# A change to a kernel

A Trainium2 kernel in raw Bass. Each change is traced through the code before it is run; then its result is given, and at the end why.

## The inputs

From the reference program:

~~~python
kernel_name = 'mk_flamingo_gated_d1_seqx_r4_15d10f'
~~~

The reference program's inputs, by name, type and shape:

~~~text
x: float32 [8, 100, 1024]
ctx_4096: float32 [8, 361, 1024]
g_xattn: float32 [1]
g_ffn: float32 [1]
L0_xattn_Wq: float32 [1024, 4096]
L0_xattn_Wk: float32 [1024, 1024]
L0_xattn_Wv: float32 [1024, 1024]
L0_xattn_Wo: float32 [4096, 1024]
L0_xattn_q_norm_w: float32 [128]
L0_xattn_k_norm_w: float32 [128]
L0_ffn_router_w: float32 [8, 1024]
L0_ffn_router_b: float32 [8]
L0_ffn_A: float32 [8, 16, 1024]
L0_ffn_Bm: float32 [8, 1024, 16]
~~~

## The kernel

This version passes the check below. Parts that the changes do not touch are left out, as marked.

~~~python
from contextlib import ExitStack
import numpy as np
import concourse.bass as bass
from concourse import mybir
F32 = mybir.dt.float32
F32R = mybir.dt.float32r
U32 = mybir.dt.uint32
ACT = mybir.ActivationFunctionType
ALU = mybir.AluOpType
AX = mybir.AxisListType
P = 128
B = 8
NQ = 100
# ... lines 14 to 19 left out
H = 32
G = 8
R = H // G
# ... lines 23 to 27 left out
QW = R * NQ
KW = GH * HD
TB = B // 2
# ... lines 31 to 43 left out
P1, P2, P6, P5, P7, P3, P4 = range(7)
# ... lines 45 to 89 left out
W_PLAIN = (P1, P2, P4, P3)
W_SUMS = (P6, P5, P7, P4)
W_RANK = {o: n for n, o in enumerate(W_SUMS)}
_q, _p = POS[NT, Q[0]], POS[NT - 1, P1]
# ... lines 94 to 97 left out
W_LOAD = {(NT - 3, P5): 0, (NT - 3, P3): 1, (NT - 2, P5): 2, (NT - 2, P3): 3}
X0 = 2
UNITS = G * B
AHEAD = 9
QB = 2 * R
LAST_Q = UNITS - AHEAD
OUT0 = LAST_Q
PARTS = 7
GQ = G // 2
CHUNKS = ([(P1, c) for c in range(GQ)] + [(P7, c) for c in range(GQ)] + [(o, c) for c in range(GQ) for o in (P5, P6)] +
# ... lines 108 to 120 stand in the diff
for _t in range(B // 2):
    for _i, _a in enumerate((0, 2, 3, 4, 5)):
        FFN_AT.setdefault(4 * _t + _a, []).append((_i, _t))
def cols(t):
    return min(P, ROWS_M - t * P)
def build(nc, x, ctxT, Wq, Wkv, Wo, AR, BmT, vecs, rows, out):
    with ExitStack() as ctx:
        def sem(name):
            return ctx.enter_context(nc.semaphore(name))
        def sb(name, shape, dt=F32):
            return ctx.enter_context(nc.sbuf_tensor(name, shape, dt))
        xnT_d = nc.dram_tensor("xnT_d", [P, C, B * NQ], F32).ap()
        xh_d = nc.dram_tensor("xh_d", [P, 2, TB, C, NQ], F32).ap()
        xl_d = nc.dram_tensor("xl_d", [P, 2, TB, C, NQ], F32).ap()
        kT_d = nc.dram_tensor("kT_d", [P, G, 2, 2 * ROWS_M], F32).ap()
        v_d = nc.dram_tensor("v_d", [2 * ROWS_M, G, 2, HD], F32).ap()
# ... lines 137 to 142 stand in the diff
        wqk = sb("wqk", [P, 1])
        rowc = sb("rowc", [P, 2 + 2 * E])
        gates_t = sb("gates_t", [P, 2])
        cffn = sb("cffn", [P, 1])
        rq = sb("rq", [P, G, B * R])
# ... lines 148 to 151 left out
        ms = sb("ms", [P, B * R])
# ... lines 153 to 162 left out
        def at(name, offset, shape, dt=F32):
            return nc.alloc_sbuf_tensor_at(name, shape, dt, offset=base + offset)
        KB = 1024
        HI, LO, AOP = 0, 56 * KB, 112 * KB
        RAW = AOP + 16 * KB
        TMP = RAW + 16 * KB
# ... lines 169 to 186 left out
        sq = at("sq", HI + 51200, [P, 2, TW])
        xT_lo = at("xT_lo", LO, [P, 2, TB, C, NQ], F32R)
        pr = at("pr", LO + 25600, [P, 2, R, NK])
        pT_hi = at("pT_hi", LO + 40352, [P, KT, QW], F32R)
        pT_lo = at("pT_lo", LO + 46752, [P, KT, QW], F32R)
        ao = at("ao", LO + 53152, [P, 2, QW])
        q_hi = at("q_hi", AOP, [P, 2, QW], F32R)
        q_lo = at("q_lo", AOP + 3200, [P, 2, QW], F32R)
# ... lines 195 to 200 left out
        wo_raw = at("wo_raw", TMP, [P, 2, R, 512])
        at_hi = at("at_hi", HI, [P, 2, TB, QW], F32R)
        at_lo = at("at_lo", HI + 12800, [P, 2, TB, QW], F32R)
        oT_late = at("oT_late", HI + 25600, [P, C, TW])
# ... lines 205 to 215 stand in the diff
        xr = at("xr", RAW, [P, 2, D])
        ar = at("ar", AOP, [P, C, AE])
        bm = at("bm", AOP + 6400, [P, D])
        SM = TMP + 22 * KB + 512
# ... lines 220 to 293 left out
        q_done = sem("q_done")
# ... lines 295 to 298 left out
        rq_done = sem("rq_done")
# ... lines 300 to 303 left out
        q_lo_done = sem("q_lo_done")
# ... lines 305 to 315 left out
        ao_stored = [sem("ao_stored0"), sem("ao_stored1")]
        wo_in = [sem("wo_in0"), sem("wo_in1")]
        wo_hi_done = sem("wo_hi_done")
        wo_lo_done = sem("wo_lo_done")
        wo_used = sem("wo_used")
        t_in = [sem("t_in0"), sem("t_in1")]
# ... lines 322 to 327 stand in the diff
        oT_dve = sem("oT_dve")
        ffn_in = sem("ffn_in")
        xr_in = [sem("xr_in0"), sem("xr_in1")]
        t1_done = sem("t1_done")
# ... lines 332 to 356 left out
        def a_src(i):
# ... lines 358 to 363 left out
            return {P1: raw[:, 0, 0:KC, 0:n], P2: raw[:, 0, KC:C, 0:n], P4: raw[:, 1, KC:C, 0:n],
                    P6: st[:, 1, :, 0:n], P5: st[:, 0, :, 0:n], P7: st[:, 2, :, 0:n], P3: st[:, 1, :, 0:n]}[o]
        def t_src(n):
            return wr[:, (0, 3, 2, 1)[n]]
        def combined(engine, sums, copies, k):
            if k in PLAIN:
                engine.wait_ge(copies, PLAIN.index(k) + 1)
            else:
                engine.wait_ge(sums, winograd_steps(k))
        def bank_of(j):
# ... lines 374 to 376 left out
            return BK if o == P2 else CK if o in (P5, P3) else CHAIN[k % 2]
        def rows_at(k, m):
            return m * ROWS_M + k % NT * P
        def stored(u):
            return 16 * (u // 2 + 1)
        def out_bank(t):
# ... lines 383 to 392 stand in the diff
            return (t + TB) % B
        @block.sync
        def _(sp):
            def load_w(i):
# ... lines 397 to 400 left out
            def load_kv(k, m):
# ... lines 402 to 405 left out
                elif k > 2:
                    sp.wait_ge(a_lo_done, OIDX[k - 2, P4 if m else P2] + 1)
# ... lines 408 to 436 left out
            def store_x(b):
                sp.wait_ge(xt_lo_done, b + 1)
                th = b // TB
                s = x_stored[b % 2]
                sp.dma_start(xnT_d[:, :, b * NQ:(b + 1) * NQ], xTr[:, b % 2]).then_inc(s, 16)
                sp.dma_start(xh_d[:, th, b % TB], xTh[:, b % 2].bitcast(F32)).then_inc(s, 16)
                sp.dma_start(xl_d[:, th, b % TB], xTl[:, b % 2].bitcast(F32)).then_inc(s, 16)
# ... lines 444 to 495 left out
            def load_kT(u):
                g, b = u // B, u % B
                if u >= 2:
                    sp.wait_ge(s_done, 4 * (u - 2) + 4)
                r0 = b // TB * ROWS_M + b % TB * NC
                l0 = b // TB * ROWS_M + CTX_M + b % TB * NQ
                src = kT_d[:, g]
                sp.dma_start(kT[:, u % 2, :, 0:NC].bitcast(F32), src[:, :, r0:r0 + NC]).then_inc(kT_in[u % 2], 16)
                sp.dma_start(kT[:, u % 2, :, NC:NK].bitcast(F32), src[:, :, l0:l0 + NQ]).then_inc(kT_in[u % 2], 16)
            def load_vv(u):
# ... lines 506 to 510 left out
                dst = vv[:, u % 2].bitcast(F32)
                sp.dma_start(dst[0:ROWS[0], 0], v_d[r0:r0 + ROWS[0], g]).then_inc(vv_in[u % 2], 16)
                sp.dma_start(dst[0:ROWS[1], 1:3], v_d[r0 + OFF[1]:r0 + NC, g].rearrange("(t r) l d -> r t l d", t=2)
                             ).then_inc(vv_in[u % 2], 16)
                sp.dma_start(dst[0:NQ, 3], v_d[l0:l0 + NQ, g]).then_inc(vv_in[u % 2], 16)
# ... lines 516 to 554 stand in the diff
                sp.dma_start(tb[:, n % 2], Wo.rearrange("n (k c) p r d -> c r p (n k) d", k=2)[n // R, n % R]).then_inc(t_in[n % 2], 16)
            def store_t(n):
                sp.wait_ge(t_sum, 4 * n + 4)
                sp.dma_start(wt_d.rearrange("t c p r d -> c r p t d")[n // R, n % R], tb[:, n % 2]).then_inc(t_stored[n % 2], 16)
            for m in range(2):
                store_k(STEPS - 1, m)
            sp.wait_ge(k_stored, 16 * 2 * STEPS)
            for m in range(2):
                sp.wait_ge(v_stored[m], 16 * STEPS)
            load_kT(0)
# ... lines 565 to 612 stand in the diff
                    load_res(0)
                    load_res(1)
            def next_res(t):
                sp.wait_ge(x1_done, 2 * t + 2)
                load_res(t + 2)
            next_res(0)
            load_chunk(FIRST_OF[P3])
            load_chunk(FIRST_OF[P3] + 1)
            next_res(1)
            load_chunk(FIRST_OF[P3] + 2)
            store(0)
            load_chunk(FIRST_OF[P3] + 3)
# ... lines 625 to 637 left out
        def _(pool):
            pool.memset(ident[:], 0.0).then_inc(pool_consts, 1)
            pool.memset(mhalf[:], -0.5).then_inc(pool_consts, 1)
# ... lines 641 to 644 left out
            def sums(k):
# ... lines 646 to 650 left out
                if last:
                    pool.wait_ge(a_lo_done, OIDX[last, P5] + 1)
                pool.tensor_tensor(st[:, 0, :, 0:n], raw[:, 1, 0:KC], raw[:, 1, KC:C], ALU.add).then_inc(s_sum, 1)
                if last:
                    pool.wait_ge(a_lo_done, OIDX[last, P7] + 1)
                pool.tensor_tensor(st[:, 2, :, 0:n], raw[:, 0, 0:KC], raw[:, 1, 0:KC], ALU.subtract).then_inc(s_sum, 1)
            def second_sum(k):
                n = cols(k % NT)
                last = winograd_before(k)
                if last:
                    pool.wait_ge(a_lo_done, OIDX[last, P3] + 1)
                pool.wait_ge(s_sum, 4 * winograd_steps(k) - 3)
                pool.tensor_tensor(st[:, 1, :, 0:n], st[:, 0, :, 0:n], kvr[:, k % 2, 0, 0:KC, 0:n], ALU.subtract).then_inc(s_sum, 1)
            def last_sum(k):
                n = cols(k % NT)
                pool.wait_ge(a_lo_done, OIDX[k, P6] + 1)
                pool.tensor_tensor(st[:, 1, :, 0:n], kvr[:, k % 2, 0, KC:C, 0:n], st[:, 1, :, 0:n],
                                   ALU.subtract).then_inc(s_sum, 1)
            def key_rms(k, m):
                v, n = 2 * k + m, cols(k % NT)
                pool.wait_ge(ssk_done, v + 1)
                pool.tensor_tensor(msk[0:n, m], ssk[0:n, m], epst[0:n], ALU.add).then_inc(msk_done, 1)
# ... lines 673 to 675 left out
                pool.tensor_tensor(rk[0:n, m], msk[0:n, m], mhalf[0:n, 0:GH], ALU.pow).then_inc(rk_done, 1)
            def latent_rstd(b):
                pool.wait_ge(aggr_done, b + 1)
                pool.tensor_scalar(rstd[0:NQ, b, 0:1], mv[0:NQ, b, 1:2], 1.0, LN_EPS, ALU.mult, ALU.add).then_inc(var_done, 1)
                pool.wait_ge(var_done, b + 1)
                pool.tensor_tensor(rstd[0:NQ, b, 1:2], rstd[0:NQ, b, 0:1], mhalf[0:NQ, 0:1], ALU.pow).then_inc(rstd_done, 1)
            def at_product(j):
# ... lines 683 to 693 left out
                if o == P1 and k - 1 not in PLAIN:
                    second_sum(k)
                if o == P2:
                    last_sum(k)
                if o == P5 and k + 1 < STEPS and k + 1 not in PLAIN:
                    sums(k + 1)
                if o == P2 and 0 <= k - 1 - X0 < B:
                    latent_rstd(k - 1 - X0)
            for j in range(PRODUCTS + 3):
                at_product(j)
# ... lines 704 to 710 stand in the diff
                pool.tensor_scalar(pr[0:NQ, u % 2, i], pr[0:NQ, u % 2, i], rr[0:NQ, i:i + 1], None,
                                   ALU.mult).then_inc(p_done, 1)
            def weight_sum(i):
                n = i // 4
                to, a, b, minus = WT_OPS[i % 4]
                if i % 4 == 0:
                    pool.wait_ge(t_in[n % 2], 16 * (n // 2 + 1))
                elif i % 4 < 3:
# ... lines 719 to 750 stand in the diff
            pool.wait_ge(oT_act, 6)
            pool.tensor_tensor(oT_late[:, first], oT_late[:, first], oT_early[:, second], ALU.add).then_inc(mix_done, 1)
            pool.tensor_tensor(oT_early[:, second], oT_early[:, second], oT_late[:, second], ALU.add).then_inc(mix_done, 1)
            pool.wait_ge(mix_done, 2)
            pool.tensor_tensor(oT_late[:, second], oT_late[:, second], oT_late[:, first], ALU.add).then_inc(mix_done, 1)
            for t in range(B):
                if t == 2:
                    chunk_sums(FIRST_OF[P3])
                    chunk_sums(FIRST_OF[P3] + 1)
                    pool.wait_ge(oT_act, 8)
                    pool.tensor_tensor(oT_early[:, 2:4], oT_early[:, 2:4], c_tmp[:], ALU.add).then_inc(mix_done, 1)
                if t == 3:
                    chunk_sums(FIRST_OF[P3] + 2)
                    chunk_sums(FIRST_OF[P3] + 3)
                pool.wait_ge(ag2_done, t + 1)
                pool.tensor_scalar(mv2[0:NQ, t, 0:1], mv[0:NQ, t, 1:2], 1.0, LN_EPS, ALU.mult, ALU.add).then_inc(va2_done, 1)
                pool.wait_ge(va2_done, t + 1)
                pool.tensor_tensor(mv2[0:NQ, t, 1:2], mv2[0:NQ, t, 0:1], mhalf[0:NQ, 0:1], ALU.pow).then_inc(rs2_done, 1)
        @block.tensor
        def _(pe):
# ... lines 771 to 841 left out
            def query_part(n, c):
                h, th = n // 2, n % 2
                if c == 0:
                    pe.wait_ge(wq_lo_done, h + 1)
                    if h == 0:
                        pe.wait_ge(xT_in[th], 32)
# ... lines 848 to 853 left out
                if c == C - 1:
                    mm.then_inc(q_done, 1)
            def squares(n):
                g, i, th = n // QB, n // 2 % R, n % 2
# ... lines 858 to 877 left out
            def scores(u, i):
                a = 4 * u + i
                if i == 0:
                    pe.wait_ge(kT_in[u % 2], 32 * (u // 2 + 1))
                    pe.wait_ge(q_lo_done, u + 1)
# ... lines 883 to 912 left out
            def chunk_head(m, i, half=None):
                k = m % 2
                o, c = CHUNKS[m]
                if m < G:
                    pe.wait_ge(wo_lo_done, 8 * m + 2 * i + 2)
                elif i == 0:
                    pe.wait_ge(wo_lo_done, split_after(m))
                if i == c == 0 and half != 1:
                    if o == P1:
                        pe.wait_ge(ms_done, 2 * G)
                        pe.wait_ge(pT_lo_done, 4 * OUT0)
                    if o == P5:
                        pe.wait_ge(pT_lo_done, 4 * UNITS)
                        pe.wait_ge(exp_done, 4 * UNITS)
# ... lines 927 to 991 left out
            def last_slot(u):
                def x_(j):
                    part = PARTS * (u - OUT0 - 1) + j
                    chunk_head(part // 2 // R, part // 2 % R, part % 2)
# ... lines 996 to 1091 left out
        def _(act):
# ... lines 1093 to 1103 left out
            def plain_hi(h, n):
                o = W_PLAIN[n]
                if h == n == 0:
                    act.wait_ge(wr_first, 16)
                    act.activation(w_hi[:, o, 0:2], wr[:, 0, 0:2], ACT.Copy).then_inc(w_first[0], 1)
                    operand_hi(0)
                    act.wait_ge(wr_in[0], 16)
                    act.activation(w_hi[:, o, 2:KC], wr[:, 0, 2:KC], ACT.Copy).then_inc(w_plain_hi, 1)
# ... lines 1112 to 1115 left out
                act.activation(w_hi[:, o], wr[:, n], ACT.Copy).then_inc(w_plain_hi, 1)
            def weight_hi(h, n):
# ... lines 1118 to 1123 left out
                act.activation(w_hi[:, o], t_src(n), ACT.Copy).then_inc(w_hi_done, 1)
            def square_keys(k, m):
# ... lines 1126 to 1129 left out
                else:
                    act.wait_ge(prod_done, POS[k, Q[3] if k in PLAIN else P4] + 1)
# ... lines 1132 to 1144 left out
            def values_hi(k, m):
# ... lines 1146 to 1152 left out
                act.activation(vst[0:n, m, :, 0], cb[0:n, 1 + m].rearrange("p (g d) -> p g d", g=GH), ACT.Copy).then_inc(v_hi_done, 1)
            def copy_plain(k, i, o, bank, done):
# ... lines 1155 to 1160 left out
                act.activation(cb[:, i], ps[bank][:, 0:KW], ACT.Copy).then_inc(done, 1)
            def keep_p1(k):
                n = cols(k % NT)
                act.wait_ge(prod_done, POS[k, P1] + 1)
                if k >= 1:
                    act.wait_ge(kn_done, 2 * (k - 1) + 1)
                act.activation(cb[0:n, 0], ps[CHAIN[k % 2]][0:n, 0:KW], ACT.Copy).then_inc(p1_done, 1)
            def keep_u2(k):
                n = cols(k % NT)
                act.wait_ge(prod_done, POS[k, P6] + 1)
                if k >= 1:
                    act.wait_ge(v_lo_done, 2 * (k - 1) + 2)
                act.activation(cb[0:n, 1], ps[CHAIN[k % 2]][0:n, 0:KW], ACT.Copy).then_inc(u2_done, 1)
            def keep_u3(k):
                n = cols(k % NT)
                act.wait_ge(prod_done, POS[k, P7] + 1)
                if k >= 1:
                    act.wait_ge(v_lo_done, 2 * (k - 1) + 1)
                act.activation(cb[0:n, 2], ps[CHAIN[k % 2]][0:n, 0:KW], ACT.Copy).then_inc(u3_done, 1)
# ... lines 1180 to 1187 left out
            def latents_hi(b):
                act.wait_ge(xt_raw_done, b + 1)
                act.activation(xTh[:, b % 2], xTr[:, b % 2], ACT.Copy).then_inc(xt_hi_done, 1)
            def wq_split(h):
                act.wait_ge(wq_in[h % 2], 16 * (h // 2 + 1))
                if h >= 2:
                    act.wait_ge(q_done, 2 * (h - 2) + 2)
                act.activation(wq_hi[:, h % 2], wq_raw[:, h % 2], ACT.Copy).then_inc(wq_hi_done, 1)
            def load_xT(th):
                act.dma_start(xT_hi[:, th].bitcast(F32), xh_d[:, th]).then_inc(xT_in[th], 16)
                act.dma_start(xT_lo[:, th].bitcast(F32), xl_d[:, th]).then_inc(xT_in[th], 16)
# ... lines 1199 to 1203 left out
            def at_product(j):
# ... lines 1205 to 1244 left out
                if (k, o) == (STEPS - 1, P6):
                    act.wait_ge(prod_done, POS[STEPS - 1, P2] + 1)
# ... lines 1247 to 1249 left out
                if (k, o) == (STEPS - 1, P7):
                    act.wait_ge(prod_done, POS[STEPS - 1, P5] + 1)
# ... lines 1252 to 1254 left out
            def query_squares(n):
                act.wait_ge(q_done, n + 1)
# ... lines 1257 to 1262 left out
            def q_split(u):
# ... lines 1264 to 1267 left out
                act.activation(q_hi[:, u % 2], q_raw[:, u // B % 2, b], ACT.Copy).then_inc(q_hi_done, 1)
# ... lines 1269 to 1274 left out
            def p_split(u, t):
                act.wait_ge(pt_done, 4 * u + t + 1)
                act.activation(pT_hi[0:ROWS[t], t], ps[ptbank(u, t)][0:ROWS[t], 0:QW], ACT.Copy).then_inc(pT_hi_done, 1)
            def exps(u, i):
# ... lines 1279 to 1284 left out
                act.activation(pr[0:NQ, u % 2, i], ps[BS[i % 2]][0:NQ, 0:NK], ACT.Exp, bias=nm[0:NQ, i:i + 1],
                               scale=rq[0:NQ, g, R * b + i:R * b + i + 1], accum_out=rs[0:NQ, i:i + 1]).then_inc(exp_done, 1)
            def keep_attn(u):
                act.wait_ge(pv_done, u + 1)
                if u >= 2:
                    act.wait_ge(ao_stored[u % 2], stored(u - 2))
                act.activation(ao[:, u % 2], ps[BPV][:, 0:QW], ACT.Copy).then_inc(ao_done, 1)
# ... lines 1292 to 1314 stand in the diff
                    if o == P2:
                        to = c_tmp[:, n - 2]
                    else:
                        to = {P1: oT_early, P7: oT_late, P5: oT_late}[o][:, n + 4 * (o == P5)]
                    act.activation(to, ps[n + 4 * (o in UPPER)][:, 0:TW], ACT.Copy).then_inc(oT_act, 1)
            def slot(u):
                n = u + AHEAD - 1
                prev = u >= 1
                if n < 2 * H:
# ... lines 1324 to 1358 left out
            def last_slot(u):
                m = u - OUT0
                def x_(i):
                    if m < G:
                        chunk_piece(m, i)
# ... lines 1364 to 1366 left out
                if u + 1 < UNITS:
                    q_split(u + 1)
                x_(0)
                p_split(u - 1, 1)
# ... lines 1371 to 1379 stand in the diff
                keep_attn(u - 1)
            for u in range(OUT0):
                slot(u)
            bare_slot(OUT0)
            for u in range(OUT0 + 1, UNITS):
                last_slot(u)
            for t in range(KT):
                p_split(UNITS - 1, t)
                if t == 0:
                    chunk_weights(G)
                if t == 2:
                    chunk_heads(G)
            def turned_y(t):
# ... lines 1393 to 1395 left out
                for n in range(2):
                    act.activation(yT[:, t % 2, 4 * n:4 * n + 4].rearrange("p c q -> p (c q)"), ps[experts_bank(t) + n][:, 0:4 * NQ],
                                   ACT.Copy).then_inc(yT_done, 1)
# ... lines 1399 to 1403 left out
            def turned_h(t):
# ... lines 1405 to 1407 left out
                act.activation(hwT[:], ps[experts_bank(t) + 1][:, 0:NQ], ACT.Copy).then_inc(hwT_done, 1)
            keep_attn(UNITS - 1)
            accumulators(P7)
            for m in range(G + 1, TAIL0 + 1):
                if m == LAST_OF[P5] + 2:
                    accumulators(P5)
                chunk_weights(m)
# ... lines 1415 to 1420 stand in the diff
                    if i == 2:
# ... lines 1422 to 1429 stand in the diff
            turned_h(TB - 1)
            a, b, c, d = range(TB, B)
            for do, t in ((turned_y, a), (exps2, a), (turned_y, b), (turned_h, a), (turned_y, c), (exps2, b),
# ... lines 1433 to 1435 left out
        def _(dve):
            dve.memset(ones[:], 1.0).then_inc(ones_done, 1)
            def operand_lo(i):
                n = cols(OPS[i][0] % NT)
                dve.wait_ge(a_hi_done, i + 1)
                dve.tensor_tensor(a_lo[:, i % RING, :, 0:n], a_src(i), a_hi[:, i % RING, :, 0:n],
                                  ALU.subtract).then_inc(a_lo_done, 1)
            def plain_lo(h, n):
                o = W_PLAIN[n]
                if h == n == 0:
                    dve.wait_ge(w_first[0], 1)
                    dve.tensor_tensor(w_lo[:, o, 0:2], wr[:, 0, 0:2], w_hi[:, o, 0:2], ALU.subtract).then_inc(w_first[1], 1)
                    operand_lo(0)
                    dve.wait_ge(w_plain_hi, 1)
                    dve.tensor_tensor(w_lo[:, o, 2:KC], wr[:, 0, 2:KC], w_hi[:, o, 2:KC], ALU.subtract).then_inc(w_plain, 1)
                    return
                dve.wait_ge(w_plain_hi, 4 * h + n + 1)
                dve.tensor_tensor(w_lo[:, o], wr[:, n], w_hi[:, o], ALU.subtract).then_inc(w_plain, 1)
            def weight_lo(h, n):
                dve.wait_ge(w_hi_done, 4 * h + n + 1)
                dve.tensor_tensor(w_lo[:, W_SUMS[n]], t_src(n), w_hi[:, W_SUMS[n]], ALU.subtract).then_inc(w_lo_done, 1)
            def weight_sum(h, n):
                to, x, y, op = ((2, 3, 2, ALU.subtract), (0, 2, 0, ALU.add), (1, 1, 0, ALU.subtract), (3, 3, 0, ALU.subtract))[n]
                dve.wait_ge(w_plain, 4 * h + 4)
                if n != T3:
                    dve.wait_ge(t_done, 4 * h + (1 if n == T2 else 2))
                dve.tensor_tensor(wr[:, to], wr[:, x], wr[:, y], op).then_inc(t_done, 1)
            def key_sums(k, m):
# ... lines 1464 to 1467 left out
                dve.tensor_reduce(ssk[0:n, m], kn[0:n, m].rearrange("p (g d) -> p g d", g=GH), AX.X, ALU.add).then_inc(ssk_done, 1)
# ... lines 1469 to 1476 left out
            def keys_lo(k, m):
                v, n = 2 * k + m, cols(k % NT)
                dve.wait_ge(kT_hi_done, v + 1)
                dve.scalar_tensor_tensor(out=kst[:, :, 1, 0:n], in0=ps[KTB[m]][:].rearrange("p (g r) -> p g r", g=GH)[:, :, 0:n],
                                         scalar=wqk[:], in1=kst[:, :, 0, 0:n], op0=ALU.mult,
                                         op1=ALU.subtract).then_inc(kT_lo_done, 1)
            def values_lo(k, m):
                v, n = 2 * k + 1 - m, cols(k % NT)
                dve.wait_ge(v_hi_done, v + 1)
                dve.tensor_tensor(vst[0:n, m, :, 1], cb[0:n, 1 + m].rearrange("p (g d) -> p g d", g=GH), vst[0:n, m, :, 0],
                                  ALU.subtract).then_inc(v_lo_done, 1)
            def add_bank(k, i, bank, done):
                n = cols(k % NT)
                return dve.tensor_tensor(cb[0:n, i], ps[bank][0:n, 0:KW], cb[0:n, i], ALU.add).then_inc(done, 1)
            def sum_c11(k):
                dve.wait_ge(prod_done, POS[k, P2] + 1)
# ... lines 1493 to 1497 left out
            def sum_c12(k):
                dve.wait_ge(prod_done, POS[k, P3] + 1)
# ... lines 1500 to 1507 left out
            def normalise_latents(b):
                dve.wait_ge(rstd_done, b + 1)
                dve.wait_ge(aggr_done, b + 1)
                dve.tensor_scalar(xa[0:NQ, b % 2], xa[0:NQ, b % 2], mv[0:NQ, b, 0:1], rstd[0:NQ, b, 1:2],
                                  ALU.subtract, ALU.mult).then_inc(xn_done, 1)
            def latents_lo(b):
                dve.wait_ge(xt_hi_done, b + 1)
                dve.tensor_tensor(xTl[:, b % 2], xTr[:, b % 2], xTh[:, b % 2], ALU.subtract).then_inc(xt_lo_done, 1)
            def wq_split(h):
                dve.wait_ge(wq_hi_done, h + 1)
                dve.tensor_tensor(wq_lo[:, h % 2], wq_raw[:, h % 2], wq_hi[:, h % 2], ALU.subtract).then_inc(wq_lo_done, 1)
# ... lines 1519 to 1523 left out
            def at_product(j):
                k, o = SEQ[min(j, PRODUCTS - 1)]
                def summed(name):
                    return (name, j) in WHEN and WHEN[name, j] not in PLAIN
# ... lines 1528 to 1570 left out
                if k == NT + 5 and o in (P2, P5):
                    wq_split(int(o == P5))
                if k == 2 and o == P7:
# ... lines 1574 to 1577 left out
            def copy_queries(n):
                g, i, th = n // QB, n // 2 % R, n % 2
                dve.wait_ge(sq_done, n + 1)
                if g >= 2:
                    dve.wait_ge(q_lo_done, B * (g - 2) + TB * th + TB)
                dve.tensor_copy(q_raw[:, g % 2, TB * th:TB * th + TB, i * NQ:(i + 1) * NQ],
                                ps[QBANK[n % 2]][:, 0:TW].rearrange("p (b q) -> p b q", b=TB)).then_inc(qc_done, 1)
            def mean_squares(n):
                g, th = n // QB, n % 2
                if n % QB < QB - 2:
# ... lines 1588 to 1594 stand in the diff
                                  1.0 / HD, RMS_EPS, ALU.mult, ALU.add).then_inc(ms_done, 1)
            def next_wq(n):
                if n % 2 == 1 and n // 2 + 2 < H:
                    wq_split(n // 2 + 2)
            def q_split(u):
                dve.wait_ge(q_hi_done, u + 1)
                dve.tensor_tensor(q_lo[:, u % 2], q_raw[:, u // B % 2, u % B], q_hi[:, u % 2], ALU.subtract).then_inc(q_lo_done, 1)
# ... lines 1602 to 1605 left out
            for n in range(AHEAD - 1):
# ... lines 1607 to 1612 left out
            mean_squares(AHEAD - 2)
            q_split(0)
            def p_split(u, t):
# ... lines 1616 to 1618 left out
                dve.tensor_tensor(pT_lo[0:ROWS[t], t], ps[ptbank(u, t)][0:ROWS[t], 0:QW],
                                  pT_hi[0:ROWS[t], t], ALU.subtract).then_inc(pT_lo_done, 1)
            def maxima(u, i):
                a, g, b = 4 * u + i, u // B, u % B
# ... lines 1623 to 1629 stand in the diff
                dve.scalar_tensor_tensor(out=nm[0:NQ, i:i + 1], in0=mx[0:NQ, i:i + 1], scalar=-1.0,
                                         in1=rq[0:NQ, g, R * b + i:R * b + i + 1], op0=ALU.mult,
                                         op1=ALU.mult).then_inc(nm_done, 1)
            def inverse(u, i):
# ... lines 1634 to 1638 left out
            def chunk_piece(m, i):
                k = m % 2
                dve.wait_ge(wo_hi_done, 8 * m + 2 * i + 1)
                dve.tensor_tensor(wo_lo[:, k, i], wo_raw[:, k, i], wo_hi[:, k, i], ALU.subtract).then_inc(wo_lo_done, 1)
                dve.wait_ge(wo_hi_done, 8 * m + 2 * i + 2)
                dve.tensor_tensor(at_lo[:, k, :, i * NQ:(i + 1) * NQ], at_raw[k][:, :, i * NQ:(i + 1) * NQ],
                                  at_hi[:, k, :, i * NQ:(i + 1) * NQ], ALU.subtract).then_inc(wo_lo_done, 1)
            def chunk_weights(m):
                dve.wait_ge(wo_hi_done, split_after(m) - 1)
# ... lines 1648 to 1654 stand in the diff
                if o == P6:
                    dve.wait_ge(oT_act, 2)
                if o in (P4, P3):
                    dve.wait_ge(mix_done, 3)
                for n in (0, 1) if o in (P1, P7, P5, P2) else range(4):
                    acc = ps[bank + n][:, 0:TW]
                    if o in (P1, P7, P5):
                        to = {P1: oT_early, P7: oT_late, P5: oT_late}[o][:, n + 4 * (o == P5)]
                        dve.tensor_copy(to, acc).then_inc(oT_dve, 1)
                        continue
                    to = oT_late[:, n] if o == P4 else oT_early[:, n] if o == P2 else oT_early[:, 4 + n]
                    dve.tensor_tensor(to, acc, oT_early[:, n] if o == P6 else to, ALU.add).then_inc(oT_dve, 1)
            def slot(u):
                n = u + AHEAD - 1
# ... lines 1669 to 1711 left out
            def last_slot(u):
                m = u - OUT0
                def x_(i):
                    if m < G:
                        chunk_piece(m, i)
# ... lines 1717 to 1721 left out
                if u + 1 < UNITS:
                    q_split(u + 1)
                x_(0)
                p_split(u - 1, 1)
                maxima(u, 2)
                inverse(u, 2)
# ... lines 1728 to 1736 stand in the diff
            for u in range(OUT0):
                slot(u)
            bare_slot(OUT0)
            for u in range(OUT0 + 1, UNITS):
                last_slot(u)
            for t in range(KT):
                p_split(UNITS - 1, t)
                if t == 0:
                    chunk_weights(G)
                if t == 2:
                    chunk_heads(G)
            def residual(t):
# ... lines 1749 to 1752 left out
                for n in range(2):
                    dve.scalar_tensor_tensor(out=x1[0:NQ, t % 4, n * 512:(n + 1) * 512], in0=ps[out_bank(t) + n][0:NQ, :],
                                             scalar=gates_t[0:NQ, 0:1], in1=xr[0:NQ, t % 2, n * 512:(n + 1) * 512],
                                             op0=ALU.mult, op1=ALU.add).then_inc(x1_done, 1)
# ... lines 1757 to 1761 left out
            def norm(t):
# ... lines 1763 to 1766 left out
                dve.tensor_scalar(y[0:NQ, t % 2], x1[0:NQ, t % 4], mv[0:NQ, t, 0:1], mv2[0:NQ, t, 1:2],
                                  ALU.subtract, ALU.mult).then_inc(y_done, 1)
            def route_top(t):
                dve.wait_ge(ae_done, t + 1)
                dve.tensor_tensor(lg[0:NQ], ps[experts_bank(t)][0:NQ, ER:AE], rowc[0:NQ, 2:2 + E], ALU.add).then_inc(lg_done, 1)
# ... lines 1772 to 1778 left out
            def route_gates(t):
                dve.wait_ge(ex_done, t + 1)
                dve.tensor_reduce(exs[0:NQ], ex[0:NQ], AX.X, ALU.add).then_inc(gate_step, 1)
# ... lines 1782 to 1792 left out
                dve.tensor_tensor(we[0:NQ], wa[0:NQ], wb[0:NQ], ALU.add).then_inc(wsum_done, 1)
# ... lines 1794 to 1803 left out
            def final(t):
# ... lines 1805 to 1809 left out
                for n in range(2):
                    dve.scalar_tensor_tensor(out=x2[0:NQ, t % 2, n * 512:(n + 1) * 512], in0=ps[experts_bank(t) + n][0:NQ, :],
                                             scalar=cffn[0:NQ], in1=x1[0:NQ, t % 4, n * 512:(n + 1) * 512],
                                             op0=ALU.mult, op1=ALU.add).then_inc(x2_done, 1)
# ... lines 1814 to 1873 left out
~~~

## The check

Each version is built for the chip and then run in the instruction-level simulator with its race detector on. The run must end, and the outputs must be finite and agree with the reference within bounds. A version can fail by a data race, a semaphore race, a deadlock, NaN or inf, wrong values, a read of memory that it has not written, or a refusal by the build. The simulator fills memory that was never written with NaN and refuses most reads of bytes that still belong to an earlier tile. The race detector takes semaphore waits and drains, with what follows from them, as order. Queue order serves between TensorE's matmuls and transposes, except in the row-tile case below; on another engine it does not order a compute instruction's write after an earlier compute instruction's read, whatever the distance. It also counts as data races, when nothing orders them, two engines on one PSUM bank and 32-partition quadrant, reads included; two matmuls from different row tiles of one tiling mode into one bank and quadrant; and two Pool instructions in which different Q7 cores both read or both write the same 16 partitions, the cores being counted from each operand's start partition. A wait on an engine's compute instruction covers its earlier compute instructions. Most reads of SBUF or PSUM bytes last written under another tensor's name are refused, padding included.

## Change 1, to the kernel above

~~~diff
--- before.py
+++ after.py
@@ -108,13 +108,18 @@
           [(o, c) for o in (P4, P2, P3) for c in range(GQ)])
 FIRST_OF = {o: CHUNKS.index((o, 0)) for o in range(7)}
 LAST_OF = {o: CHUNKS.index((o, GQ - 1)) for o in range(7)}
-A_OF = {P1: ((0, 0),), P7: ((0, 0), (1, 0)), P5: ((1, 0), (1, 1)), P6: ((0, 0),), P4: ((1, 1),), P2: ((0, 1),), P3: ((0, 1),)}
-LOADS = {P1: 2, P7: 3, P5: 3, P6: 2, P4: 2, P2: 2, P3: 3}
-SUMMED = (P7, P5, P6, P3)
+A_OF = {P1: ((0, 0),), P7: (), P5: ((1, 0), (1, 1)), P6: ((0, 0),), P4: ((1, 1),), P2: ((0, 1),), P3: ((0, 1),)}
+A_LOADS = {P1: 1, P7: 1, P5: 2, P6: 1, P4: 1, P2: 1, P3: 2}
+SUMMED = (P5, P6, P3)
 WT_OF = {P6: 0, P4: 1, P7: 2, P5: 3}
 WT_OPS = ((2, 3, 2, True), (0, 2, 0, False), (3, 3, 0, True), (1, 1, 0, True))
 WT_STEPS = GQ * R
-WT_FIRST = 3
+WT_AT = {}
+for _n in range(4 * WT_STEPS):
+    WT_AT.setdefault(max(-1, (_n - 4) * 6 // 7), []).append(_n)
+WT_DONE = {n: next(u for u in WT_AT if 4 * n + 3 in WT_AT[u]) for n in range(WT_STEPS)}
+S3_AT = 34
+S3_STEPS = GQ * TB
 UPPER = (P5, P4)
 TAIL0 = FIRST_OF[P2]
 FFN_AT = {}
@@ -137,6 +142,7 @@
         at_d = nc.dram_tensor("at_d", [G, B, P, QW], F32).ap()
         wt_d = nc.dram_tensor("wt_d", [4, GQ, P, R, 512], F32).ap()
         s2_d = nc.dram_tensor("s2_d", [GQ, P, TB, QW], F32).ap()
+        s3_d = nc.dram_tensor("s3_d", [GQ, P, TB, QW], F32).ap()
         ident = sb("ident", [P, P])
         mhalf = sb("mhalf", [P, B * R])
         qkw = sb("qkw", [P, 2])
@@ -205,11 +211,16 @@
         x1 = at("x1", HI + 38400, [P, 4, D])
         at_raw = (at("at_raw0", RAW + 8 * KB, [P, TB, QW]), at("at_raw1", TMP + 16 * KB, [P, TB, QW]))
         at_more = at("at_more", LO, [P, 2, TB, QW])
+        at_far = at("at_far", HI + 38400, [P, 2, TB, QW])
         oT_early = at("oT_early", LO + 12800, [P, C, TW])
         c_tmp = at("c_tmp", LO + 48640, [P, 2, TW])
         wo_hi = at("wo_hi", WR, [P, 2, R, 512], F32R)
         wo_lo = at("wo_lo", WR + 16 * KB, [P, 2, R, 512], F32R)
         oT = (oT_late, oT_early)
+        a21 = (at_raw[0][:], at_far[:, 0])
+        a22 = (at_more[:, 0], at_far[:, 1])
+        a11 = (at_raw[1][:], at_more[:, 1])
+        s3b = [(at_raw[n % 2][:, n // 2 * 2], at_raw[n % 2][:, n // 2 * 2 + 1]) for n in range(4)]
         y = at("y", LO + 25600, [P, 2, D])
         yT = at("yT", LO + 33792, [P, 2, C, NQ])
         x2 = at("x2", LO + 40192, [P, 2, D])
@@ -322,6 +333,10 @@
         t_sum = sem("t_sum")
         t_stored = [sem("t_stored0"), sem("t_stored1")]
         at_sum = sem("at_sum")
+        at_in = [sem(f"at_in{i}") for i in range(4)]
+        s3_in = [sem(f"s3_in{i}") for i in range(4)]
+        s3_sum = sem("s3_sum")
+        s3_stored = [sem(f"s3_stored{i}") for i in range(4)]
         s2_stored = sem("s2_stored")
         mix_done = sem("mix_done")
         oT_act = sem("oT_act")
@@ -383,10 +398,13 @@
             return 0 if t in (TB + 1, TB + 3) else 4
         def experts_bank(t):
             return (2, 6, 4, 0)[t - TB] if t >= TB else 6
+        def a_raw(m):
+            o, c = CHUNKS[m]
+            return a21[c % 2] if o == P5 else a11[c % 2] if o == P6 else at_raw[m % 2][:]
         def split_after(m):
             return 8 * (m + 1) if m < G else 8 * G + 2 * (m + 1 - G)
-        def out_loaded(m):
-            return 16 * sum(LOADS[CHUNKS[n][0]] for n in range(m % 2, m + 1, 2))
+        def a_loaded(m):
+            return 16 * sum(A_LOADS[CHUNKS[n][0]] for n in range(m % 4, m + 1, 4))
         def summed(m):
             return R * sum(o in SUMMED for o, c in CHUNKS[:m + 1])
         def batch_of(t):
@@ -516,39 +534,70 @@
             def store_attn(u):
                 sp.wait_ge(ao_done, u + 1)
                 sp.dma_start(at_d[u // B, u % B], ao[:, u % 2]).then_inc(ao_stored[u % 2], 16)
-            def load_chunk(m):
+            def load_weights(m):
                 o, c = CHUNKS[m]
-                k = m % 2
                 if m < 2:
-                    sp.wait_ge(t_stored[k], 16 * WT_STEPS // 2)
+                    sp.wait_ge(t_stored[m], 16 * WT_STEPS // 2)
                 else:
                     sp.wait_ge(wo_lo_done, split_after(m - 2))
-                if m == FIRST_OF[P7]:
-                    sp.wait_ge(q_done, 2 * H)
-                for th, gh in A_OF[o]:
-                    for i in range(2):
-                        sp.wait_ge(ao_stored[i], stored((GQ * gh + c) * B + th * TB + 2 + i))
                 if o in WT_OF:
                     w = wt_d[WT_OF[o], c]
                 else:
                     w = Wo[int(o == P3), c if o == P1 else GQ + c]
-                sp.dma_start(wo_raw[:, k], w).then_inc(wo_in[k], 16)
-                if m >= 2 and CHUNKS[m - 1][0] in SUMMED:
-                    sp.wait_ge(at_sum, summed(m - 1))
-                if m == LAST_OF[P6] + 2:
+                sp.dma_start(wo_raw[:, m % 2], w).then_inc(wo_in[m % 2], 16)
+            def load_heads_of(m):
+                o, c = CHUNKS[m]
+                k = m % 2
+                into = at_in[m % 4]
+                for th, gh in A_OF[o]:
+                    for i in range(2):
+                        sp.wait_ge(ao_stored[i], stored((GQ * gh + c) * B + th * TB + 2 + i))
+                if m < 2:
+                    for i in range(4):
+                        sp.wait_ge(s3_stored[i], 16 * S3_STEPS // 4)
+                elif o in (P5, P6) and c >= 2 or m - 2 > LAST_OF[P6]:
+                    sp.wait_ge(wo_lo_done, split_after(m - (4 if o in (P5, P6) else 2)))
+                elif m - 2 <= LAST_OF[P7]:
+                    sp.wait_ge(wo_lo_done, split_after(m - 2))
+                if o == P5 and c == 0:
+                    sp.wait_ge(q_done, 2 * H)
+                if o == P5 and c == 1:
+                    sp.wait_ge(q_lo_done, UNITS)
+                if o == P5 and c >= 2:
+                    sp.wait_ge(at_sum, summed(m - 3))
+                if o == P6 and c >= 2:
+                    sp.wait_ge(s2_stored, 16 * (c - 1))
+                if o == P4 and c < 2:
+                    sp.wait_ge(at_sum, summed(LAST_OF[P6] - 2))
+                    sp.wait_ge(wo_lo_done, split_after(LAST_OF[P6] - 2))
+                    sp.wait_ge(s2_stored, 16 * (GQ - 1))
+                if o == P3 and c < 2:
                     sp.wait_ge(s2_stored, 16 * GQ)
-                dst = [at_raw[k][:], at_more[:, k]]
-                if o == P6:
-                    dst = dst[1:]
+                if o == P3 and c >= 2:
+                    sp.wait_ge(at_sum, summed(m - 2))
+                if o == P7:
+                    sp.dma_start(at_raw[k][:], s3_d[c]).then_inc(into, 16)
+                dst = {P5: (a21[c % 2], a22[c % 2]), P6: (a11[c % 2],)}.get(o, (at_raw[k][:],))
                 for (th, gh), to in zip(A_OF[o], dst):
-                    sp.dma_start(to, at_d[GQ * gh + c, TB * th:TB * th + TB].rearrange("b p q -> p b q")).then_inc(wo_in[k], 16)
+                    sp.dma_start(to, at_d[GQ * gh + c, TB * th:TB * th + TB].rearrange("b p q -> p b q")).then_inc(into, 16)
                 if o == P3:
-                    if c == 0:
-                        sp.wait_ge(s2_stored, 16 * GQ)
-                    sp.dma_start(at_more[:, k], s2_d[c]).then_inc(wo_in[k], 16)
+                    sp.dma_start(at_more[:, k], s2_d[c]).then_inc(into, 16)
+            def load_chunk(m):
+                load_weights(m)
+                load_heads_of(m)
+            def load_s3(n):
+                if n >= 4:
+                    sp.wait_ge(s3_stored[n % 4], 16 * (n // 4))
+                for th in range(2):
+                    u = n // TB * B + th * TB + n % TB
+                    sp.wait_ge(ao_stored[u % 2], stored(u))
+                    sp.dma_start(s3b[n % 4][th], at_d[u // B, u % B]).then_inc(s3_in[n % 4], 16)
+            def store_s3(n):
+                sp.wait_ge(s3_sum, n + 1)
+                sp.dma_start(s3_d[n // TB, :, n % TB], s3b[n % 4][0]).then_inc(s3_stored[n % 4], 16)
             def store_s2(c):
                 sp.wait_ge(at_sum, summed(FIRST_OF[P6] + 2 * c))
-                sp.dma_start(s2_d[c], at_raw[1][:]).then_inc(s2_stored, 16)
+                sp.dma_start(s2_d[c], a11[c % 2]).then_inc(s2_stored, 16)
             def load_t(n):
                 if n >= 2:
                     sp.wait_ge(t_stored[n % 2], 16 * (n // 2))
@@ -565,48 +614,55 @@
             load_vv(0)
             load_kT(1)
             load_vv(1)
-            load_t(0)
-            load_t(1)
             def load_heads(n):
                 h = n // 2 + 2
                 if n % 2 == 1 and 4 <= h < H:
                     load_wq(h)
             for n in range(AHEAD):
                 load_heads(n)
-                if n in (2, 4, 7):
-                    store_t((2, 4, 7).index(n))
-                if n in (3, 5, 8):
-                    load_t(2 + (3, 5, 8).index(n))
+                if n == AHEAD - 2:
+                    load_t(0)
+                    load_t(1)
             for u in range(UNITS):
                 load_heads(u + AHEAD)
+                if 1 <= u < UNITS - 1:
+                    load_kT(u + 1)
+                for n in range(WT_STEPS):
+                    if u == WT_DONE[n] + 1:
+                        store_t(n)
+                    if u == WT_DONE[n] + 2 and n + 2 < WT_STEPS:
+                        load_t(n + 2)
+                if 0 <= u - S3_AT - 2 < S3_STEPS:
+                    store_s3(u - S3_AT - 2)
+                if 0 <= u - S3_AT < S3_STEPS:
+                    load_s3(u - S3_AT)
+                if u in (OUT0 - 2, OUT0 - 1):
+                    load_chunk(u - OUT0 + 2)
                 if OUT0 + 1 <= u:
                     load_chunk(u - OUT0 + 1)
+                if u == UNITS - 1:
+                    load_heads_of(G + 2)
+                    load_heads_of(G + 3)
                 if u >= 1:
-                    if u + 1 < UNITS:
-                        load_kT(u + 1)
                     store_attn(u - 1)
                     if u + 1 < UNITS:
                         load_vv(u + 1)
-                n = u // 4 + WT_FIRST - 1
-                if u >= 4 and u % 4 == 0 and n < WT_STEPS:
-                    store_t(n)
-                if u >= 4 and u % 4 == 1 and n + 2 < WT_STEPS:
-                    load_t(n + 2)
-                if u in (OUT0 - 3, OUT0 - 2):
-                    load_chunk(u - OUT0 + 3)
-            store_s2(0)
-            load_chunk(G + 2)
+            load_weights(G + 2)
             store_attn(UNITS - 1)
+            load_weights(G + 3)
             def load_res(t):
                 sp.dma_start(xr[0:NQ, t % 2], x[batch_of(t)]).then_inc(xr_in[t % 2], 16)
             def store(t):
                 sp.wait_ge(x2_done, 2 * t + 2)
                 sp.dma_start(out[batch_of(t)], x2[0:NQ, t % 2]).then_inc(x2_stored[t % 2], 16)
-            for m in range(G + 3, FIRST_OF[P3]):
-                if CHUNKS[m - 1][0] == P6:
-                    store_s2(CHUNKS[m - 1][1])
-                load_chunk(m)
-                if m == FIRST_OF[P4]:
+            for m in range(G + 4, FIRST_OF[P3]):
+                if m % 2 == 0 and m <= LAST_OF[P6] + 1:
+                    store_s2((m - G - 4) // 2)
+                if m == LAST_OF[P6] + 2:
+                    store_s2(GQ - 1)
+                load_heads_of(m)
+                load_weights(m)
+                if m == FIRST_OF[P4] + 2:
                     sp.wait_ge(pv_done, UNITS)
                     sp.dma_start(ar[:], AR).then_inc(ffn_in, 16)
                     sp.dma_start(bm[:], BmT).then_inc(ffn_in, 16)
@@ -704,7 +760,8 @@
             def unit_rms(u):
                 g, b = u // B, u % B
                 pool.wait_ge(ms_done, 2 * g + b // TB + 1)
-                pool.tensor_tensor(rq[0:NQ, g, R * b:R * b + R], ms[0:NQ, R * b:R * b + R], mhalf[0:NQ, 0:R], ALU.pow).then_inc(rq_done, 1)
+                c = slice(R * b, R * (b + TB))
+                pool.tensor_tensor(rq[0:NQ, g, c], ms[0:NQ, c], mhalf[0:NQ, 0:R * TB], ALU.pow).then_inc(rq_done, 1)
             def scale(u, i):
                 a = 4 * u + i
                 pool.wait_ge(rr_done, a + 1)
@@ -719,32 +776,33 @@
                     pool.wait_ge(t_sum, i)
                 pool.tensor_tensor(tb[:, n % 2, to], tb[:, n % 2, a], tb[:, n % 2, b],
                                    ALU.subtract if minus else ALU.add).then_inc(t_sum, 1)
+            def early_sum(n):
+                pool.wait_ge(s3_in[n % 4], 32 * (n // 4 + 1))
+                pool.tensor_tensor(s3b[n % 4][0], s3b[n % 4][0], s3b[n % 4][1], ALU.subtract).then_inc(s3_sum, 1)
             def chunk_sums(m):
                 o, c = CHUNKS[m]
-                k = m % 2
-                pool.wait_ge(wo_in[k], out_loaded(m))
+                pool.wait_ge(at_in[m % 4], a_loaded(m))
                 if o == P6:
                     pool.wait_ge(at_sum, summed(m - 1))
-                    pool.wait_ge(wo_lo_done, split_after(m - 2))
-                    if c:
-                        pool.wait_ge(s2_stored, 16 * c)
-                for i in range(R):
-                    q = slice(i * NQ, (i + 1) * NQ)
-                    pool.tensor_tensor(at_raw[k][:, :, q], at_raw[0 if o == P6 else k][:, :, q], at_more[:, k, :, q],
-                                       ALU.add if o == P5 else ALU.subtract).then_inc(at_sum, 1)
-            for i in range(4 * WT_FIRST):
+                to, x, y = {P5: (a21[c % 2], a21[c % 2], a22[c % 2]), P6: (a11[c % 2], a21[c % 2], a11[c % 2]),
+                            P3: (at_raw[m % 2], at_raw[m % 2], at_more[:, m % 2])}[o]
+                for b in range(TB):
+                    pool.tensor_tensor(to[:, b], x[:, b], y[:, b], ALU.add if o == P5 else ALU.subtract).then_inc(at_sum, 1)
+            unit_rms(0)
+            for i in WT_AT[-1]:
                 weight_sum(i)
-            unit_rms(0)
             for u in range(UNITS):
-                if u + 1 < UNITS:
+                if u % TB == TB - 1 and u + 1 < UNITS:
                     unit_rms(u + 1)
                 for i in range(R):
                     scale(u, i)
-                if u + 4 * WT_FIRST < 4 * WT_STEPS:
-                    weight_sum(u + 4 * WT_FIRST)
-                if FIRST_OF[P7] <= u - OUT0 + 1 <= LAST_OF[P7]:
-                    chunk_sums(u - OUT0 + 1)
-            for m in range(FIRST_OF[P5], LAST_OF[P6] + 1):
+                for i in WT_AT.get(u, ()):
+                    weight_sum(i)
+                if 0 <= u - S3_AT - 1 < S3_STEPS:
+                    early_sum(u - S3_AT - 1)
+                if u == UNITS - 2:
+                    chunk_sums(FIRST_OF[P5])
+            for m in range(FIRST_OF[P6], LAST_OF[P6] + 1):
                 chunk_sums(m)
             first, second = (slice(0, C // 2), slice(C // 2, C))
             pool.wait_ge(oT_dve, 10)
@@ -1292,23 +1350,24 @@
             def chunk_piece(m, i):
                 k = m % 2
                 if i == 0:
-                    act.wait_ge(wo_in[k], out_loaded(m))
+                    act.wait_ge(wo_in[k], 16 * (m // 2 + 1))
+                    act.wait_ge(at_in[m % 4], a_loaded(m))
                 if m >= 2:
                     act.wait_ge(wo_used, R * (m - 2) + i + 1)
                 act.activation(wo_hi[:, k, i], wo_raw[:, k, i], ACT.Copy).then_inc(wo_hi_done, 1)
-                if CHUNKS[m][0] in SUMMED:
-                    act.wait_ge(at_sum, summed(m - 1) + i + 1)
                 act.activation(at_hi[:, k, :, i * NQ:(i + 1) * NQ], at_raw[k][:, :, i * NQ:(i + 1) * NQ], ACT.Copy).then_inc(wo_hi_done, 1)
             def chunk_weights(m):
                 k = m % 2
-                act.wait_ge(wo_in[k], out_loaded(m))
+                act.wait_ge(wo_in[k], 16 * (m // 2 + 1))
                 if m >= 2:
                     act.wait_ge(wo_used, R * (m - 1))
                 act.activation(wo_hi[:, k], wo_raw[:, k], ACT.Copy).then_inc(wo_hi_done, 1)
             def chunk_heads(m):
                 if CHUNKS[m][0] in SUMMED:
                     act.wait_ge(at_sum, summed(m))
-                act.activation(at_hi[:, m % 2], at_raw[m % 2][:], ACT.Copy).then_inc(wo_hi_done, 1)
+                else:
+                    act.wait_ge(at_in[m % 4], a_loaded(m))
+                act.activation(at_hi[:, m % 2], a_raw(m), ACT.Copy).then_inc(wo_hi_done, 1)
             def accumulators(o):
                 act.wait_ge(wo_used, R * (LAST_OF[o] + 1))
                 for n in (2, 3):
@@ -1371,9 +1430,9 @@
                 exps(u, 2)
                 p_split(u - 1, 2)
                 exps(u, 3)
-                x_(1)
                 if PARTS * (u - OUT0 - 1) + 4 == 2 * R * FIRST_OF[P7]:
                     accumulators(P1)
+                x_(1)
                 p_split(u - 1, 3)
                 x_(2)
                 x_(3)
@@ -1415,6 +1474,8 @@
                 chunk_heads(m)
             for n in range(4 * GQ):
                 m = TAIL0 + n // 2 + 1
+                if n == 2 * GQ:
+                    accumulators(P2)
                 for i, t in sorted(FFN_AT.get(n - 1, ())):
                     if i == 1:
                         turned_y(t)
@@ -1422,8 +1483,6 @@
                         exps2(t)
                     if i == 3:
                         turned_h(t)
-                if n == 2 * GQ:
-                    accumulators(P2)
                 if m < len(CHUNKS):
                     (chunk_heads if n % 2 else chunk_weights)(m)
             exps2(TB - 1)
@@ -1588,7 +1647,7 @@
                     return
                 dve.wait_ge(ss_done, n + 1)
                 if g >= 1:
-                    dve.wait_ge(rq_done, B * (g - 1) + TB * th + TB)
+                    dve.wait_ge(rq_done, 2 * (g - 1) + th + 1)
                 c0, c1 = R * TB * th, R * TB * (th + 1)
                 dve.tensor_scalar(ms[0:NQ, c0:c1].rearrange("p (n o) -> p n o", o=1),
                                   ps[SS][0:NQ, 2 * c0:2 * c1].rearrange("p (n o) -> p n o", o=2)[:, :, 0:1],
@@ -1623,7 +1682,7 @@
                 dve.wait_ge(s_done, a + 1)
                 dve.tensor_reduce(mx[0:NQ, i:i + 1], ps[BS[i % 2]][0:NQ, 0:NK], AX.X, ALU.max).then_inc(mx_done, 1)
                 if i == 0:
-                    dve.wait_ge(rq_done, u + 1)
+                    dve.wait_ge(rq_done, u // TB + 1)
                 if a >= 4:
                     dve.wait_ge(exp_done, a - 3)
                 dve.wait_ge(mx_done, a + 1)
@@ -1648,7 +1707,7 @@
                 dve.tensor_tensor(wo_lo[:, m % 2], wo_raw[:, m % 2], wo_hi[:, m % 2], ALU.subtract).then_inc(wo_lo_done, 1)
             def chunk_heads(m):
                 dve.wait_ge(wo_hi_done, split_after(m))
-                dve.tensor_tensor(at_lo[:, m % 2], at_raw[m % 2][:], at_hi[:, m % 2], ALU.subtract).then_inc(wo_lo_done, 1)
+                dve.tensor_tensor(at_lo[:, m % 2], a_raw(m), at_hi[:, m % 2], ALU.subtract).then_inc(wo_lo_done, 1)
             def accumulators(o):
                 dve.wait_ge(wo_used, R * (LAST_OF[o] + 1))
                 bank = 4 * (o in UPPER)
@@ -1728,9 +1787,9 @@
                 maxima(u, 3)
                 p_split(u - 1, 2)
                 inverse(u, 3)
-                x_(1)
                 if PARTS * (u - OUT0 - 1) + 4 == 2 * R * FIRST_OF[P7]:
                     accumulators(P1)
+                x_(1)
                 p_split(u - 1, 3)
                 x_(2)
                 x_(3)
~~~

### Trace

Step 1, hunks in order.
- Constants: A_OF[P7] becomes empty; A_LOADS replaces LOADS; P7 leaves SUMMED; WT_AT/WT_DONE replace WT_FIRST; S3_AT=34, S3_STEPS=16.
- DRAM `s3_d`; `at_far` at HI+38400; views a21, a22, a11, s3b; 13 semaphores (at_in, s3_in, s3_sum, s3_stored).
- Sync: load_chunk splits into load_weights and load_heads_of; load_s3/store_s3 are new; the unit loop and tail are reordered; the FFN load moves to m=18.
- Pool: unit_rms covers four batches; weight_sum follows WT_AT; early_sum is new; chunk_sums uses the views.
- Scalar and vector: waits on wo_in/at_in, a_raw(m); accumulators(P1) moves before x_(1); accumulators(P2) moves earlier on scalar; the rq_done counts change.

Step 2, chunk numbers. P1 is 0-3, P7 4-7, P5 8/10/12/14, P6 9/11/13/15, P4 16-19, P2 20-23, P3 24-27. UNITS=64, OUT0=55.

Step 3, weight sums. `max(-1, (_n - 4) * 6 // 7)` gives n=0..3 at -1, 4 and 5 at 0, 11 at 6, 63 at 354//7=50. So WT_DONE is -1, 2, 6, ..., 50. store_t(0) is at u=0, load_t(2) at u=1, and its first use weight_sum(8) at pool u=3. Step 15 loads at u=45, is used from u=48 and stored at u=51. Does load_weights(0) at u=53 wait for a store issued later? No: all 16 are issued by 51, eight per parity, which is the 128 waited for. At u=0 store_t(0) needs unit_rms(0), hence ms_done 1 from the preamble; kT and vv of units 0 and 1 are already loaded. No cycle.

Step 4, the early difference. load_s3(n) is at u=34+n, early_sum at pool u=35+n, store at u=36+n; the last store is at 51. Slots n%4 cover both halves of both at_raw tensors. Reload waits `s3_stored[n % 4], 16 * (n // 4)`; n=4 loads at u=38, and store 0 went out at u=36. early_sum waits 32*(n//4+1), two loads of 16. Sources are n//4*8+th*4+n%4, at most 31, stored well before. The value is th0 minus th1 with gh=0, which is the old P7 formula. Before m<2 overwrites at_raw, all four s3_stored reach 64, four stores each; that also orders the later read of s3_d. Tenants of RAW+8K and TMP+16K at u=34 are declared in left-out lines; the printed lines show no user of those bytes in the unit phase.

Step 5, rms. unit_rms(u+1) runs at u%4==3, so rq_done counts 16 groups of 16 columns; `mhalf[0:NQ, 0:R * TB]` fits 32 columns. maxima waits u//4+1: u=0 wants 1, u=5 wants 2, u=63 wants 16. The refill of ms for (g,th) waits 2(g-1)+th+1, exactly the count after group (g-1,th). Needed by dve at slot 8g-2 or later; th=1 was produced at pool u=8g-5. rq columns are written once. The scalar engine reads rq after nm_done in any full reading, but the exps wait lines are left out.

Step 6, at_far's bytes. It spans HI+38400 to 51200; sq starts at 51200, oT_late ends at 38400, x1 starts at 38400. The q_raw address is in left-out lines, but the wait chosen, `sp.wait_ge(q_lo_done, UNITS)` before P5 c=1, covers every read of q_raw, because q_lo follows q_hi in each unit. Can it block? q_split(63) is in last_slot(62), and the sync engine is at u=63 with kT(63) and vv(63) already issued. No. x1's first writer is dve residual, after dve chunk_heads(15). That waits for scalar chunk_heads(15), which waited at_sum summed(15), the last Pool read of at_far. Ordered.

Step 7, reuse in P5/P6. m=12 refills at_raw[0] and at_more[:,0]: waits split_after(8) and at_sum summed(9), covering scalar, vector, and Pool's P6,0 read of a21[0]. m=14 waits 10 and 11. m=13 refills a11[0]: split_after(9) and s2_stored 16, store_s2(0) having been issued at m=12. m=15 wants 32 after store_s2(1) at m=14. m=9 waits split_after(7) for at_raw[1]. m=11 has no wait of its own; at_more[:,1] was xT_lo, and q_done 64 was already taken at m=8 on the same queue.

Step 8, s2_stored as a possible semaphore race. At m=16 store_s2(2) goes out, then the wait for 48. At m=17 store_s2(3) goes out before another wait for 48; could store 3 help meet it? The same queue had already seen 48 before issuing store 3, so nothing mixed can. P3 waits 64, all stores.

Step 9, P4 and later. m=16 and 17 wait at_sum summed(13), split_after(13) and s2_stored 48, covering both at_raw tenants (P5,2 and P6,2). m>=18 wait split_after(m-2). P3 m=24 reuses at_more after split_after(22), 25 after 23; 26 and 27 add at_sum summed(m-2).

Step 10, at_in counts. m=8 gives 16*(1+1+2)=64 on at_in[0]; m=10 the same on at_in[2]; m=9 48 on at_in[1]; m=24 adds 32. Each load of m+4 comes after a split of m or later was seen, so no two chunks fill one semaphore together. wo_in gets one load per chunk, 16*(m//2+1).

Step 11, tail order for deadlock. At u=62 sync loads chunk 8; Pool sums it at its u=62, before scale(63). That load needs split_after(6), from last_slot(61). At u=63 chunk 9 needs split 7 from last_slot(62); heads 10 and 11 follow, then store_attn(62). load_weights(10) precedes store_attn(63) and wants split 8, which dve does at p_split(63,2), before keep_attn(63). load_weights(12) wants split 10, whose heads are already loaded. No cycle.

Step 12, moved accumulators. P1's fires at u=60 and waits for `wo_used` 16, reached with parts 28-31 of chunk 3; chunk_piece(5,1), now behind it, feeds chunk 5 only. P2's waits for chunk 23, finished before n=8; exps2(1), now after it, feeds later FFN work. The tensor-engine loops are partly left out, but no printed wait makes chunk 23 depend on exps2(1).

Step 13, legality. The Trainium skill says GpSimd cannot touch PSUM; every new Pool operand is SBUF. The views are [P,4,400], their slices [P,400], with all partitions in dim 0. at_far, s3_d and the views are written under the same tensors before being read.

Step 14, weighing. No fault was followed to an end. Riskiest is the load into at_far, closed by `sp.wait_ge(q_lo_done, UNITS)`, with the early use of at_raw at u=34 second, resting on an unseen layout. The forecast is a pass.

Verdict before the run: it passes the check (chance of passing: 85 in 100).

### Result

The version passed the check. It also gave the right result on a Trainium2 chip.

## Why change 1 passed

A near version failed with a semaphore race:

~~~text
SemaphoreRace: SP (I-1473) increments semaphore 204:at_in0 from 96 to 112 and is not ordered after Pool (I-2950)'s wait for it >= 96, which can be met by SP (I-1454) (incremented it to 80), SP (I-1455) (incremented it to 96) and also by SP (I-1455) (incremented it to 96) and this update: on hardware the wait may pass after either.
~~~

From that version to this one:

~~~diff
--- before.py
+++ after.py
@@ -334,5 +334,5 @@
         t_stored = [sem("t_stored0"), sem("t_stored1")]
         at_sum = sem("at_sum")
-        at_in = [sem("at_in0"), sem("at_in1")]
+        at_in = [sem(f"at_in{i}") for i in range(4)]
         s3_in = [sem(f"s3_in{i}") for i in range(4)]
         s3_sum = sem("s3_sum")
@@ -405,5 +405,5 @@
             return 8 * (m + 1) if m < G else 8 * G + 2 * (m + 1 - G)
         def a_loaded(m):
-            return 16 * sum(A_LOADS[CHUNKS[n][0]] for n in range(m % 2, m + 1, 2))
+            return 16 * sum(A_LOADS[CHUNKS[n][0]] for n in range(m % 4, m + 1, 4))
         def summed(m):
             return R * sum(o in SUMMED for o, c in CHUNKS[:m + 1])
@@ -549,5 +549,5 @@
                 o, c = CHUNKS[m]
                 k = m % 2
-                into = at_in[k]
+                into = at_in[m % 4]
                 for th, gh in A_OF[o]:
                     for i in range(2):
@@ -782,5 +782,5 @@
             def chunk_sums(m):
                 o, c = CHUNKS[m]
-                pool.wait_ge(at_in[m % 2], a_loaded(m))
+                pool.wait_ge(at_in[m % 4], a_loaded(m))
                 if o == P6:
                     pool.wait_ge(at_sum, summed(m - 1))
@@ -1352,5 +1352,5 @@
                 if i == 0:
                     act.wait_ge(wo_in[k], 16 * (m // 2 + 1))
-                    act.wait_ge(at_in[k], a_loaded(m))
+                    act.wait_ge(at_in[m % 4], a_loaded(m))
                 if m >= 2:
                     act.wait_ge(wo_used, R * (m - 2) + i + 1)
@@ -1367,5 +1367,5 @@
                     act.wait_ge(at_sum, summed(m))
                 else:
-                    act.wait_ge(at_in[m % 2], a_loaded(m))
+                    act.wait_ge(at_in[m % 4], a_loaded(m))
                 act.activation(at_hi[:, m % 2], a_raw(m), ACT.Copy).then_inc(wo_hi_done, 1)
             def accumulators(o):
~~~

The place that could most easily have broken is the early load of chunks 10 and 11. At `u == UNITS - 1` the sync engine issues `load_heads_of(G + 2)`, which has no wait on Pool's `chunk_sums(8)`.

The line that keeps it right is `at_in = [sem(f"at_in{i}") for i in range(4)]`, used with `m % 4`. Chunks 0, 4 and 8 give at_in[0] 16 + 16 + 32 = 64, and chunk 10 fills at_in[2]. The next load on at_in[0] is chunk 12. It first waits `split_after(8)` and `summed(9)`, and Pool reaches that sum only after its wait for chunk 8.

The near version chose the semaphore by parity. Chunks 0, 2, 4, 6 take at_in0 to 64, chunk 8's two loads take it to 80 and 96, and chunk 10's first load takes it to 112. Those are the message's numbers, so I-1454 and I-1455 are likely chunk 8's loads, I-1473 chunk 10's and I-2950 the wait in `chunk_sums(8)`.

The message rests on this rule: an increment that a wait does not count, but that could help to meet it, is refused when it is ordered neither after that wait nor after the increments that the wait counted. The Trainium skill's DMA page gives the chip reason: a DMA's 16 increments land separately, so a later DMA's early ones can fill an earlier one's count. The near version on a chip: not run.

The trace in hindsight. The forecast was right. Step 10 decided it: its 64 on at_in[0], the same on at_in[2], 48 on at_in[1], and each load of m+4 following a seen split of m or later all recount.

Step 7 is false in "m=11 has no wait of its own": `load_heads_of(11)` waits on both `ao_stored` semaphores for its source. It lacks only a wait for its destination, which the earlier q_done wait of 64 covers.

Step 14 named at_far as riskiest; the near run points to the semaphores of step 10.

Steps 4, 5, 6 and 12 leaned partly on left-out lines: the tenants of the at_raw bytes, the exps waits, q_raw's address and the tensor loops. The simulator run settles those doubts for the checker; the chip run gave the right result.

To carry over. When a change issues a later chunk's DMA before an earlier chunk's consumer has waited, count which loads share a semaphore and check that every load on it is issued only after the previous wait on it is known to have passed, or after the loads which that wait counts are known to have landed.
